# A change to a kernel

A Trainium2 kernel in raw Bass. Each change is traced through the code before it is run; then its result is given, and at the end why.

## The inputs

From the reference program:

~~~python
kernel_name = 'mk_cond_seq_d4_seqx_r4_2608f1'
~~~

The reference program's inputs, by name, type and shape:

~~~text
x: float32 [32, 64, 256]
cond_1024: float32 [32, 256]
mask_BxS_bf0: bool [32, 64]
L0_cond_w_adaln1: float32 [512, 256]
L0_cond_b_adaln1: float32 [512]
L0_cond_w_adaln2: float32 [512, 256]
L0_cond_b_adaln2: float32 [512]
L0_cond_wq: float32 [256, 256]
L0_cond_bq: float32 [256]
L0_cond_wk: float32 [256, 256]
L0_cond_bk: float32 [256]
L0_cond_wv: float32 [256, 256]
L0_cond_bv: float32 [256]
L0_cond_wo: float32 [256, 256]
L0_cond_bo: float32 [256]
L0_cond_w1: float32 [1024, 256]
L0_cond_b1: float32 [1024]
L0_cond_w2: float32 [256, 1024]
L0_cond_b2: float32 [256]
L1_cond_norm1_w: float32 [256]
L1_cond_norm1_b: float32 [256]
L1_cond_norm2_w: float32 [256]
L1_cond_norm2_b: float32 [256]
L1_cond_adaln1_W: float32 [256, 768]
L1_cond_adaln1_b: float32 [768]
L1_cond_adaln2_W: float32 [256, 768]
L1_cond_adaln2_b: float32 [768]
L1_cond_in_proj_W: float32 [256, 1024]
L1_cond_conv_w: float32 [512, 1, 4]
L1_cond_conv_b: float32 [512]
L1_cond_x_proj_W: float32 [512, 80]
L1_cond_dt_proj_W: float32 [16, 512]
L1_cond_dt_proj_b: float32 [512]
L1_cond_A_log: float32 [512, 32]
L1_cond_Dp: float32 [512]
L1_cond_out_proj_W: float32 [512, 256]
L1_cond_w1: float32 [256, 384]
L1_cond_w2: float32 [256, 384]
L1_cond_w3: float32 [384, 256]
L2_cond_Wqkv: float32 [256, 768]
L2_cond_Wproj: float32 [256, 256]
L2_cond_bproj: float32 [256]
L2_cond_W1: float32 [256, 1024]
L2_cond_b1: float32 [1024]
L2_cond_W2: float32 [1024, 256]
L2_cond_b2: float32 [256]
L2_cond_g1: float32 [256]
L2_cond_be1: float32 [256]
L2_cond_g2: float32 [256]
L2_cond_be2: float32 [256]
L2_cond_Wada: float32 [256, 1536]
L2_cond_bada: float32 [1536]
L3_cond_adaln_mamba_w: float32 [256, 768]
L3_cond_adaln_mamba_b: float32 [768]
L3_cond_adaln_mlp_w: float32 [256, 768]
L3_cond_adaln_mlp_b: float32 [768]
L3_cond_mlp_w1: float32 [256, 512]
L3_cond_mlp_w2: float32 [256, 512]
L3_cond_mlp_w3: float32 [512, 256]
L3_cond_fwd_in_w: float32 [256, 1024]
L3_cond_fwd_xproj_w: float32 [512, 640]
L3_cond_fwd_dt_bias: float32 [512]
L3_cond_fwd_A_log: float32 [512, 64]
L3_cond_fwd_D: float32 [512]
L3_cond_fwd_out_w: float32 [512, 256]
L3_cond_bwd_in_w: float32 [256, 1024]
L3_cond_bwd_xproj_w: float32 [512, 640]
L3_cond_bwd_dt_bias: float32 [512]
L3_cond_bwd_A_log: float32 [512, 64]
L3_cond_bwd_D: float32 [512]
L3_cond_bwd_out_w: float32 [512, 256]
~~~

## The kernel

This version passes the check below. Parts that the changes do not touch are left out, as marked.

~~~python
import itertools
from contextlib import ExitStack
import numpy as np
import concourse.bass as bass
from concourse import mybir
P = 128
D = 256
KC = D // P
BATCH, SEQ = 32, 64
TOKENS = BATCH * SEQ
T = 512
NBLK = TOKENS // T
BB = T // SEQ
PAIRS = BB // 2
TT = T // P
# ... lines 16 to 18 left out
DI = 512
DC = DI // P
SCALED = 3
# ... lines 22 to 61 left out
RUNS = 2 * NBLK
HIDDEN1 = 3
LOOKAHEAD = 3
RING = 4
DECAYS = {1: 6, 3: 7}
INPUTS = 3
MADE_HERE = 2
PREPARE = 10
def normalises(r):
# ... lines 71 to 76 stand in the diff
    if r >= 3 and r % 2:
        jobs += [("down1", DC, 3)]
    if r >= 1:
        jobs += [(f"ytb{j}", 1, 3) for j in range(DC)] + [(f"out{c}", DC, 3) for c in range(KC)]
    if run:
        jobs += [("z0", KC, 3), ("z1", KC, 3)]
    if normalises(r):
        jobs += [("mean", 1, 3)]
    if run:
        jobs += [("z2", KC, 3), ("z3", KC, 3 if closes(r) else 7)]
    if normalises(r) and r % 2:
        jobs += [("var", 1, 14)]
    if head:
        jobs += [("in0", KC, 3)]
    if closes(r):
        jobs += [("var", 1, 3)]
    if head:
        jobs += [("in1", KC, 3), ("in2", KC, 3), ("in3", KC, 3 if closes(r) else 12)]
    if closes(r):
        jobs += [(f"gate{j}", KC, 3) for j in range(DC - 1)] + [("gate3", KC, 11)]
        jobs += [(f"up{j}", KC, 3) for j in range(DC)]
    if head:
        jobs += [(f"dt{j}", DC, 3) for j in range(DC)] + [("bc", DC, 3 if closes(r) else 9)]
    if closes(r):
        jobs += [("down0", DC, 5)]
    if head:
        jobs += [("bt", 1, 3)] + [(f"dtx{t}", 1, 3) for t in range(TT)]
    return jobs
def pipe_jobs1(r):
    head, tail = r < RUNS - 1, r >= 2 and r % 2 == 0
    first, gated = r % 2 == 1 and head, r >= 3 and r % 2 == 1 or r == RUNS
    norms = tail or r % 2 == 1 and r > 0
    jobs = []
    if tail:
        jobs += [(f"ytb{j}", 1, 3) for j in range(DC)] + [(f"out{c}", DC, 3) for c in range(KC)]
# ... lines 112 to 137 left out
class Plan:
# ... lines 139 to 147 left out
    def read(self, name, later):
        return self.piece(name, self.at[name][1] - 1) + later
class Pipe:
    def __init__(self, states, together, jobs, stride, starts):
        self.states, self.together, self.jobs = states, together, jobs
# ... lines 153 to 160 left out
PIPES = {1: Pipe(32, 2, pipe_jobs1, 1, lambda r: 2 if r % 2 else 12 if r >= 2 else 28),
         3: Pipe(64, 1, pipe_jobs3, 2, lambda r: 2 if r >= 3 and r % 2 else 13 if r >= 1 else 3)}
SKIPS = (17, 19, 21, 23)
def pipe_steps1():
    pe, act, dve, pool = [], [], [], []
    for r in range(-1, RUNS + 1):
        head, tail = r < RUNS - 1, r >= 2 and r % 2 == 0
        first, gated = r % 2 == 1 and head, r >= 3 and r % 2 == 1 or r == RUNS
# ... lines 169 to 187 left out
        if gated:
            a += [f"gate{j}" for j in range(HIDDEN1)] + ([] if first else ["silu_g"])
        if not first:
            v += ups
        if r < RUNS and norms:
            a += ["var", "rstd"]
        if first:
# ... lines 195 to 208 left out
        for to, names in ((act, a), (dve, v), (pool, g)):
            to += [f"{n}@{r}" for n in names]
    return pe, act, dve, pool
def pipe_steps3():
    pe, act, dve, pool = [], [], [], []
    for r in range(-1, RUNS):
        run, head = 0 <= r < RUNS, r < RUNS - 1
        pe += [f"{job[0]}@{r}" for job in pipe_jobs3(r)]
        a, v, g = [], [], []
        if run:
            g += ["skip0", "skip1"]
        if r >= 1:
            a += ["yt"]
# ... lines 222 to 242 stand in the diff
        a += (["silu_x"] if head else []) + (["silu_z"] if run else [])
        if head:
            a += ["softplus", "bc", "bt", "dtx0", "dtx1"]
            v += [f"dt{j}" for j in range(DC)]
            g += ["product0", "product1"]
        if closes(r):
# ... lines 249 to 251 left out
        for to, names in ((act, a), (dve, v), (pool, g)):
            to += [f"{n}@{r}" for n in names]
# ... lines 254 to 257 left out
    pe += halves("ytb", "out", "mean", "var", "gate", "up", "down")
    act += halves("yt", "square") + by_half("var", "rstd") + halves("silu_g")
    dve += halves("yt", "ytb") + by_half("out", "x") + halves("mean", "normed", "up") + by_half("down", "end")
    pool += halves("scaled", "h")
# ... lines 262 to 334 left out
def build(nc, a, out, c_rows):
# ... lines 336 to 339 left out
    with ctx:
# ... lines 341 to 360 left out
        WC = sb("weights_c", [P, 15360])
        WORK = sb("work", [P, 21504])
        PS = ctx.enter_context(nc.psum_tensor("psum", [P, 8, T], f32))
        def region(base, at, *dims):
            n = int(np.prod(dims))
            v = base[:, at:at + n]
            if len(dims) == 1:
                return v
            names = "abcd"[:len(dims)]
            return v.rearrange(f"p ({' '.join(names)}) -> p {' '.join(names)}",
                               **{k: s for k, s in zip(names[1:], dims[1:])})
# ... lines 372 to 380 left out
        G = {0: region(WC, 6720, MLP // P, T), 2: region(WC, 9728, MLP // P, T)}
# ... lines 382 to 391 left out
        YT1 = lambda r: region(WORK, 19456, TT, DI) if r < RUNS else region(WC, 6720, TT, DI)
        SG1 = lambda r: region(WORK, 19456, HIDDEN1, T) if r < RUNS else region(WC, 6720, HIDDEN1, T)
        GLU1 = lambda r: region(WORK, 9216, HIDDEN1, T) if r < RUNS else region(WC, 13824, HIDDEN1, T)
        XDBL = region(WC, 6208, T)
        A1 = region(WC, 15168, DC, 32)
# ... lines 397 to 403 stand in the diff
                    ring=[region(WORK, 11264 + 2048 * i, T, DC) for i in range(RING)],
                    c=region(WA, 0, 2, 2, T), xs=XS1, soft=lambda r: SOFT1)}
        H3 = region(WA, 2048, KC, T)
        Z3, XS3 = region(WORK, 1024, DC, T), region(WORK, 3072, DC, T)
        SPENT = MOD[:, :, :, :, :].rearrange("p s k c b -> p (s k c b)")
        DA3 = [region(WORK, 14336 + o, T) for o in (0, 512, 1024, 1536)] + [region(WC, 5632, T), region(WC, 6144, T)]
        DA3 += [region(SPENT, 0, T)]
        YT3 = region(WA, 4096, TT, DI)
# ... lines 412 to 414 left out
        XC, SQ = region(SCR, 0, KC, T), region(SCR, 1024, KC, T)
        BCROW = region(WC, 14848, T)
        HALF = [slice(0, T // 2), slice(T // 2, T)]
        XC_L, SQ_L, RSTD_L = region(WORK, 5120, KC, T), region(WORK, 6144, KC, T), region(WORK, 7168, T)
        SG_L, GLU_L = region(WORK, 9216, DC, T), region(WORK, 11264, DC, T)
# ... lines 420 to 426 stand in the diff
            diagonal=region(WORK, 20992, 2, 2, P),
            decay=DA3,
            b=[region(WORK, 20480 + 256 * i, TT, 64) for i in range(2)],
            ring=[region(WORK, 16384, T, DC), region(WORK, 18432, T, DC),
                  region(WC, 9728, T, DC), region(WC, 11776, T, DC)],
            c=region(WA, 0, 2, 2, T), xs=XS3, soft=lambda r: SOFT3 if r >= 0 else SOFT3A)
        most = PIPES[3].states
# ... lines 434 to 437 left out
        NIL = region(WC, 14400, T)
# ... lines 439 to 444 left out
        W1 = dict(inp=region(WC, 0, KC, 2 * DI), bc=region(WC, 2048, DC, 80), dt=region(WC, 2368, DI),
                  out=region(WC, 2880, DC, D))
        WM1 = dict(w1=region(WC, 3904, KC, 384), w2=region(WC, 4672, KC, 384), w3=region(WC, 5440, HIDDEN1, D))
        W3 = dict(x=region(WC, 0, KC, DI), dt=region(WC, 1024, DC, DI), bc=region(WC, 3072, DC, P),
                  z=region(WC, 3584, KC, DI), out=region(WC, 4608, DC, D))
        WM3 = dict(w1=region(WC, 6656, KC, 512), w2=region(WC, 7680, KC, 512), w3=region(WC, 8704, 4, D))
        ADA, at = {}, 0
        for s in SITES:
            if s["w"] not in ADA:
                n = a[s["w"]].shape[1]
                if s is SITES[SITES_AHEAD]:
                    at = 11264
                ADA[s["w"]] = region(WC, at, KC, n)
                at += KC * n
        def vec(name, c):
            return ZERO[:, 0:1] if name is None else VEC[:, VCOL[name] + c:VCOL[name] + c + 1]
# ... lines 461 to 495 left out
        def _(sp):
            def load(dst, src, s):
                sp.dma_start(dst, src).then_inc(s, 16)
# ... lines 499 to 528 left out
            sp.dma_start(squares.rearrange("t (a n) c -> t a (n c)", n=TT),
                         NIL.unsqueeze(1).broadcast_to([P, most // TT, T])).then_inc(dma_nil, 16)
# ... lines 531 to 538 left out
            def c_row(l, r, rows):
                sp.wait_ge(pipe[l]["act"].semaphore, pipe[l]["act"].lead(f"bc@{r - 1}"))
                sp.dma_start(c_rows[r % 2, 0:PIPES[l].states, :], rows).then_inc(crow_out[l], 16)
# ... lines 542 to 579 left out
            sp.wait_ge(scan_sems[1]["prod_ready"], RUNS * PIPES[1].states)
# ... lines 581 to 643 left out
        def _(pe):
            def pipeline(l):
                pl, st, ss, buf = PIPES[l], pipe[l], scan_sems[l], AHEAD[l]
                mine = st["pe"]
                pe.wait_ge(dma_w[l], 16 * NW[l])
                def made(engine, name):
                    pe.wait_ge(st[engine].semaphore, st[engine].lead(name))
# ... lines 651 to 655 left out
                def first(wait):
                    return lambda k: wait() if k == 0 else None
# ... lines 658 to 664 left out
                    def product(name, readers, weights, moving, ready=None, rows=P):
                        bank = next(banks)
                        for k in range(len(moving)):
                            yield plan.piece(name, k)
                            if k == 0:
                                claim(bank, *readers)
                            if ready:
                                ready(k)
                            last = nc.tensor.matmul(PS[0:rows, bank, :], weights[k], moving[k],
                                                    start=(k == 0), stop=(k == len(moving) - 1))
                        last.then_inc(mine.sem(f"{name}@{r}"), 1)
# ... lines 676 to 685 left out
                def chunk(w, j):
                    return [w[:, k, j * P:(j + 1) * P] for k in range(w.shape[1])]
# ... lines 688 to 712 left out
                def beside1(r):
# ... lines 714 to 754 left out
                    if head:
                        for j in range(DC):
                            yield from product(f"dt{j}", [by("dve", f"dt{j}")], [W1["dt"][0:32, j * P:(j + 1) * P]],
                                               [XDBL[0:32, :]], first(lambda: made("act", f"bc@{r}")))
                    if gated:
                        for c in range(KC):
                            yield from product(f"down{c}", [by("dve", f"end{c}")], chunk(WM1["w3"], c),
                                               [GLU1(r)[:, k, :] for k in range(HIDDEN1)],
                                               lambda k: made("dve", f"up{k}@{r}"))
                    if 0 <= r and r % 2 == 0 and head:
                        for j in range(DC):
                            yield from product(f"z{j}", [by("dve", f"z{j}")], chunk(W1["inp"], DC + j), h)
                    if head:
                        yield from turn("bt", [by("act", "bt")], lambda: made("act", f"bc@{r}"),
                                        [XDBL[0:80, t * P:(t + 1) * P] for t in range(TT)], 80, 80)
                        yield from scaled_inputs(r, turn, by)
                def beside3(r):
                    product, turn, by = jobs_of(r)
                    run, head = 0 <= r < RUNS, r < RUNS - 1
                    nb = (r + 1) // 2 if r % 2 else r // 2 - 1
                    xs = [XS3[:, k, :] for k in range(DC)]
                    h = [H[:, k, :] for k in range(KC)]
                    h3 = [H3[:, k, :] for k in range(KC)]
                    def x_ready():
# ... lines 779 to 782 left out
                    def down(c, made_in):
                        yield from product(f"down{c}", [by("dve", f"end{c}")], chunk(WM3["w3"], c),
# ... lines 785 to 787 left out
                    if r >= 1:
                        yield from tail(r, product, turn, by, YT3, W3["out"],
                                        (lambda: pe.wait_ge(dma_wo, 16 * (r - 1))) if r >= 2 else None)
                    def average(name, reader, summed):
                        yield from product(name, [by("dve", reader)], [MEAN[:, :]], [SQ[:, 0, :]],
# ... lines 793 to 803 stand in the diff
                        yield from average("mean", "mean", "added")
                    if run:
                        yield from gates(2, 3)
                    if normalises(r) and r % 2:
                        yield from average("var", "normed", "squares")
                    if head:
                        yield from inputs(0)
                    if closes(r):
                        yield from average("var", "normed", "squares")
                    if head:
                        yield from inputs(1, 2, 3)
                    if closes(r):
                        for j in range(DC):
                            yield from product(f"gate{j}", [by("act", f"gate{j}")], chunk(WM3["w1"], j), h3,
                                               first(lambda: made("pool", f"h@{r}")))
                        for j in range(DC):
                            yield from product(f"up{j}", [by("dve", f"up{j}")], chunk(WM3["w2"], j), h3)
                    if head:
                        for j in range(DC):
                            yield from product(f"dt{j}", [by("dve", f"dt{j}")], chunk(W3["dt"], j), xs,
                                               first(lambda: made("act", f"silu_x@{r}")))
                        yield from product("bc", [by("act", "bc")], [W3["bc"][:, k, :] for k in range(DC)], xs)
                    if closes(r):
                        yield from down(0, r)
                    if head:
                        yield from turn("bt", [by("act", "bt")], lambda: made("act", f"bc@{r}"),
                                        [BCROW[0:64, t * P:(t + 1) * P] for t in range(TT)], 64, 64)
                        yield from scaled_inputs(r, turn, by)
                beside = beside1 if l == 1 else beside3
                def finish():
# ... lines 834 to 857 left out
                    for i in range(2):
                        made("dve", f"ytb_{i}")
                        products(f"out_{i}", (i,), [("dve", f"x_{i}")],
                                 [(chunk(W3["out"], c), [YG[:, k, HALF[i]] for k in range(DC)]) for c in range(KC)])
# ... lines 862 to 868 left out
                    for name, w, banks, reader in (("gate", "w1", ((6, 7), (0, 1)), ("act", "silu_g")),
                                                   ("up", "w2", ((2, 3), (4, 5)), ("dve", "up"))):
                        for i in range(2):
                            made("pool", f"h_{i}")
                            products(f"{name}_{i}", banks[i], [(reader[0], f"{reader[1]}_{i}")],
                                     [(chunk(WM3[w], j), [H3[:, k, HALF[i]] for k in range(KC)]) for j in range(DC)])
                    for i in range(2):
                        made("dve", f"up_{i}")
                        products(f"down_{i}", (6 + i,), [("dve", f"end_{i}")],
                                 [(chunk(WM3["w3"], c), [GLU_L[:, k, HALF[i]] for k in range(DC)]) for c in range(KC)])
                def scan_input(q):
                    s, j = divmod(q, DC)
                    r, n = divmod(s, pl.states)
                    bank = 4 + q % LOOKAHEAD
                    if j == 0:
                        if n == 0:
                            made("dve", f"dtx3@{r - 1}")
                        pe.wait_ge(ss["scaled_ready"], s + 1)
                        if n >= 2 * MADE_HERE and n % 2 == 0:
                            pe.wait_ge(diagonal_loaded[l][n // 2 % 2],
                                       16 * (r * (pl.states // 4 - MADE_HERE // 2) + n // 4 - MADE_HERE // 2 + 1))
# ... lines 890 to 897 stand in the diff
                    for t in range(scaled):
                        last = nc.tensor.transpose(PS[:, bank, t * P:(t + 1) * P],
                                                   buf["scaled"][s % INPUTS][t][:, j * P:(j + 1) * P], IDENT[:, :])
                    last.then_inc(ss["input_ready"], 1)
                def add_up(s, i):
                    r, n = divmod(s, pl.states)
                    begins, ends = s % (pl.states * pl.together) == 0, (s + 1) % (pl.states * pl.together) == 0
# ... lines 905 to 907 left out
                    if i == 0:
                        pe.wait_ge(ss["prod_ready"], s + 1)
                    flat = buf["ring"][s % RING].rearrange("p t j -> p (t j)")
# ... lines 911 to 915 left out
                    if i == TT - 1:
                        last.then_inc(ss["sum_done"], 1)
                def add_skip(r, i):
                    made("pool", f"skip{i // 2}@{r}")
                    flat = buf["dt"][(r + 1) % 2].rearrange("p j t -> p (j t)")
# ... lines 921 to 925 left out
                    if i == TT - 1:
                        last.then_inc(ss["skip_added"], 1)
# ... lines 928 to 954 left out
                def made(engine, name):
                    pe.wait_ge(st[engine].semaphore, st[engine].lead(name))
# ... lines 957 to 980 left out
                    def by(engine, name):
                        return st[engine].semaphore, st[engine].lead(f"{name}@{i}")
# ... lines 983 to 989 left out
                    def product(name, bank, reads, weights, moving, ready=None):
                        claim(bank, reads)
                        for k in range(len(moving)):
                            if ready:
                                ready(k)
                            last = nc.tensor.matmul(PS[:, bank, :], weights[k], moving[k],
                                                    start=(k == 0), stop=(k == len(moving) - 1))
                        last.then_inc(mine.sem(f"{name}@{i}"), 1)
# ... lines 998 to 1181 left out
        def _(act):
# ... lines 1183 to 1190 left out
            def pipeline(l):
                pl, st, ss, buf = PIPES[l], pipe[l], scan_sems[l], AHEAD[l]
                mine = st["act"]
                def made(engine, name):
                    act.wait_ge(st[engine].semaphore, st[engine].lead(name))
# ... lines 1196 to 1199 left out
                def copy_sums(r, yt, done):
                    yield 6
                    made("pe", f"dtx3@{r - 2}")
                    act.wait_ge(ss["sum_done"], r * pl.states)
# ... lines 1204 to 1206 left out
                def square(r, plan, done):
                    yield plan.read("mean", 5)
                    made("dve", f"mean@{r}")
                    f(SQ, XC, ACT.Square).then_inc(done("square"), 1)
                def deviation(r, plan, rstd, done):
                    yield plan.read("var", 2)
                    made("pe", f"var@{r}")
                    f(rstd, rstd, ACT.Ln, bias=EPSC[:, 0:1]).then_inc(done("var"), 1)
                    made("act", f"var@{r}")
                    f(rstd, rstd, ACT.Exp, scale=-0.5).then_inc(done("rstd"), 1)
# ... lines 1217 to 1229 left out
                def scaled_inputs(r, plan, bank, done):
                    for t in (0, 1):
                        yield plan.read(f"dtx{t}", 2)
                        made("pe", f"dtx{t}@{r}")
                        f(buf["dtx"][(r + 1) % 2][:, t, :], bank[f"dtx{t}"], ACT.Copy).then_inc(done(f"dtx{t}"), 1)
                def beside1(r):
# ... lines 1236 to 1256 left out
                    def added():
                        act.wait_ge(ss["skip_added"], r + 1)
# ... lines 1259 to 1268 left out
                    if r == RUNS:
                        yield from deviation(r, plan, bank["var"], done)
                    if gated:
                        for j in range(HIDDEN1):
                            yield plan.read(f"gate{j}", 2)
                            made("pe", f"gate{j}@{r}")
                            f(SG1(r)[:, j, :], bank[f"gate{j}"], ACT.Copy).then_inc(done(f"gate{j}"), 1)
                        if not norm1:
                            yield from gate(r, SG1(r), plan.read("gate2", 4), "gate2", "silu_g", done)
                    if r < RUNS and norms:
                        yield from deviation(r, plan, bank["var"], done)
                    if norm1:
                        yield from silu_x(plan.read("in3", 7), XS1, convolved)
# ... lines 1282 to 1284 left out
                    if 0 <= r and r % 2 == 0 and head:
                        yield from gate(r, Z1, plan.read("z3", 5), "z3", "silu_z", done, "dve")
                    if head:
                        yield plan.read("bt", 2)
# ... lines 1289 to 1293 left out
                        f(buf["b"][(r + 1) % 2], bank["bt"][:, 0:TT * 80].rearrange(
                            "p (t n) -> p t n", t=TT)[:, :, 16:48], ACT.Copy).then_inc(done("bt"), 1)
                        yield from scaled_inputs(r, plan, bank, done)
                def beside3(r):
                    plan, bank, done = jobs_of(r)
                    run, head = 0 <= r < RUNS, r < RUNS - 1
                    def copy(name, dst):
                        yield plan.read(name, 2)
                        made("pe", f"{name}@{r}")
# ... lines 1303 to 1311 stand in the diff
                        yield plan.read("gate3", 4)
                    else:
                        yield plan.read("in3" if head else "z3", 5)
                    tables(SILU)
                    if closes(r):
# ... lines 1317 to 1326 stand in the diff
                        yield from softplus(r, plan, done)
                        yield plan.read("bc", 2)
                        made("pe", f"bc@{r}")
                        if r >= 0:
                            act.wait_ge(crow_out[3], 16 * (r + 1))
                        f(BCROW, bank["bc"], ACT.Copy).then_inc(done("bc"), 1)
                        yield plan.read("bt", 2)
# ... lines 1334 to 1336 left out
                        f(buf["b"][(r + 1) % 2], bank["bt"][:, 0:TT * 64].rearrange("p (t n) -> p t n", t=TT),
# ... lines 1338 to 1340 left out
                def finish():
                    def done(name):
                        return mine.sem(name)
                    def bank_pair(first):
                        return PS[:, first:first + 2, :].rearrange("p b (j n) -> p (b j) n", n=T // 2)
                    act.wait_ge(ss["sum_done"], RUNS * pl.states)
# ... lines 1347 to 1360 left out
                def decay_of(q):
                    s, j = divmod(q, DC)
                    r, n = divmod(s, pl.states)
# ... lines 1364 to 1366 left out
                    if l == 3 and q == len(buf["decay"]) - 2:
                        act.wait_ge(steps[l - 1]["dve"].semaphore, steps[l - 1]["dve"].lead(f"end1@{NBLK}"))
                    if q >= DECAYS[l]:
                        act.wait_ge(ss["state_ready"], q - DECAYS[l] + 1)
                    seqs = buf["decay"][q % DECAYS[l]].rearrange("p (b s) -> p b s", s=SEQ)
                    dts = buf["dt"][r % 2][:, j, :].rearrange("p (b s) -> p b s", s=SEQ)
                    rate = A1[:, j, n:n + 1] if l == 1 else A3[:, r % 2, j, n:n + 1]
                    f(seqs[:, :, lo:lo + SEQ - 1], dts[:, :, lo:lo + SEQ - 1], ACT.Exp,
                      scale=rate).then_inc(ss["decay_ready"], 1)
                def scale_input(s, t):
                    r, n = divmod(s, pl.states)
                    if t == 0 and s >= INPUTS:
                        act.wait_ge(ss["input_ready"], (s - INPUTS + 1) * DC)
                    if n == 0:
                        if t == 0:
                            made("act", f"dtx1@{r - 1}")
                        if t == 2:
                            made("dve", f"dtx2@{r - 1}")
# ... lines 1385 to 1391 stand in the diff
                    if t < scaled:
                        last = f(buf["scaled"][s % INPUTS][t], buf["dtx"][r % 2][:, t, :], ACT.Copy, scale=weight)
                        if t == scaled - 1 and loaded:
                            last.then_inc(ss["scaled_ready"], 1)
                    elif not loaded:
                        f(buf["diagonal"][:, s // 2 % 2, s % 2, :], IDENT[:, :], ACT.Copy,
                          scale=weight).then_inc(ss["scaled_ready"], 1)
# ... lines 1399 to 1401 left out
                for q in range(-PREPARE, pl.scans):
# ... lines 1403 to 1406 left out
                    if q >= 0:
# ... lines 1408 to 1411 left out
                        while at is not None and (at <= step or step == pl.steps - 1):
# ... lines 1413 to 1419 left out
            def attention(l, following, preceding=None):
# ... lines 1421 to 1423 left out
                for i in range(-1 if l == 0 else 0, NBLK + 1):
                    now, mlp, nxt = 0 <= i < NBLK, i >= 1, i < NBLK
                    def made(engine, name):
                        act.wait_ge(st[engine].semaphore, st[engine].lead(f"{name}@{i}"))
# ... lines 1428 to 1441 left out
                    def square(name, centred, to):
                        made("dve", f"{name}_centred")
                        f(to, centred, ACT.Square).then_inc(done(f"{name}_square"), 1)
                    def rsqrt(name, bank, rstd):
                        made("pe", f"{name}_var")
                        f(rstd, PS[:, bank, :], ACT.Ln, bias=EPSC[:, 0:1]).then_inc(done(f"{name}_var"), 1)
                        made("act", f"{name}_var")
                        f(rstd, rstd, ACT.Exp, scale=-0.5).then_inc(done(f"{name}_rstd"), 1)
# ... lines 1450 to 1535 left out
        def _(dve):
# ... lines 1537 to 1541 left out
            def pipeline(l):
                pl, st, ss, buf = PIPES[l], pipe[l], scan_sems[l], AHEAD[l]
                mine = st["dve"]
                def made(engine, name):
                    dve.wait_ge(st[engine].semaphore, st[engine].lead(name))
# ... lines 1547 to 1552 left out
                def zero_first(q):
                    col = SEQ - 1 if q // pl.steps % 2 else 0
                    v.memset(by_sequence(buf["decay"][q % DECAYS[l]])[:, :, col:col + 1], 0.0).then_inc(ss["zeroed"], 1)
# ... lines 1556 to 1564 left out
                def tail(r, plan, bank, done, yt, z, z_made, b, between=()):
                    yield 9
                    made("pe", f"dtx3@{r - 2}")
                    dve.wait_ge(ss["sum_done"], r * pl.states)
# ... lines 1569 to 1572 left out
                    for i in range(TT):
# ... lines 1574 to 1577 left out
                        v.tensor_tensor(YG[:, :, tokens], by_chunk(bank[f"ytb{i}"]), z[:, :, tokens],
                                        ALU.mult).then_inc(done(f"ytb{i}"), 1)
# ... lines 1580 to 1591 left out
                    v.tensor_tensor(XC, XC, bank["var"].unsqueeze(1).broadcast_to([P, KC, T]),
                                    ALU.mult).then_inc(done("normed"), 1)
# ... lines 1594 to 1599 left out
                def scaled_inputs(r, plan, bank, done):
                    for t in (2, 3):
                        yield plan.read(f"dtx{t}", 3)
                        made("pe", f"dtx{t}@{r}")
                        v.tensor_copy(buf["dtx"][(r + 1) % 2][:, t, :], bank[f"dtx{t}"]).then_inc(done(f"dtx{t}"), 1)
                def convolve(r, plan, bank, done, j):
                    x = by_sequence(bank[f"in{j}"])
                    for shift in range(4):
# ... lines 1608 to 1611 left out
                        if shift == 0:
                            made("pe", f"in{j}@{r}")
                            if r >= 0:
                                dve.wait_ge(ss["skip_added"], r + 1)
# ... lines 1616 to 1620 left out
                        for d in (1, 0) if shift == 1 else (0, 1):
                            i = 2 * shift + d
                            made("dve", f"conv{j}_{ {2: 3, 3: 0, 5: 3}.get(i, i - 2) }@{r}")
                            to, plus = by_sequence(totals[d]), by_sequence(totals[0 if i == 3 else d])
# ... lines 1625 to 1628 left out
                def beside1(r):
# ... lines 1630 to 1642 left out
                    if mlp:
                        for j in range(HIDDEN1):
                            yield plan.read(f"up{j}", 3)
# ... lines 1646 to 1654 left out
                    if 0 <= r and r % 2 == 0 and head:
                        for j in range(DC):
                            yield plan.read(f"z{j}", 3)
                            made("pe", f"z{j}@{r}")
                            if r >= 2:
                                made("dve", f"ytb{TT - 1}@{r}")
                            v.tensor_copy(Z1[:, j, :], bank[f"z{j}"]).then_inc(done(f"z{j}"), 1)
                    if head:
                        yield from scaled_inputs(r, plan, bank, done)
                def beside3(r):
# ... lines 1665 to 1701 stand in the diff
                            made("pe", f"up{j}@{r}")
                            made("act", f"silu_g@{r}")
                            v.tensor_tensor(GLU3[:, j, :], SG3[:, j, :], bank[f"up{j}"],
                                            ALU.mult).then_inc(done(f"up{j}"), 1)
                    if head:
                        yield from rectify(r, plan, bank, done, f"L3_cond_{DIRS[(r + 1) % 2]}dt_bias")
                    if closes(r):
# ... lines 1709 to 1712 left out
                def finish():
# ... lines 1714 to 1718 left out
                    def bank_pair(first):
                        return PS[:, first:first + 2, :].rearrange("p b (j n) -> p (b j) n", n=T // 2)
# ... lines 1721 to 1729 left out
                    dve.wait_ge(ss["sum_done"], RUNS * pl.states)
# ... lines 1731 to 1764 left out
                for q in range(pl.scans):
                    s, j = divmod(q, DC)
                    r, step = divmod(q, pl.steps)
                    dve.wait_ge(ss["input_ready"], q + 1)
                    dve.wait_ge(ss["decay_ready"], q + 1)
                    if j == 0 and s >= RING:
                        dve.wait_ge(ss["sum_done"], s - RING + 1)
                    if step < DECAYS[l]:
                        dve.wait_ge(ss["zeroed"], r * DECAYS[l] + step + 1)
                    along = slice(None, None, -1) if r % 2 else slice(None)
                    v.tensor_tensor_scan(buf["ring"][s % RING][:, along, j], buf["decay"][q % DECAYS[l]][:, along],
                                         PS[:, 4 + q % LOOKAHEAD, along], 0.0, ALU.mult,
                                         ALU.add).then_inc(ss["state_ready"], 1)
                    soon = q + DECAYS[l] - 1
                    if q > 0 and soon < pl.scans and soon % pl.steps < DECAYS[l]:
                        dve.wait_ge(ss["state_ready"], q)
# ... lines 1781 to 1792 left out
            def attention(l, following, preceding=None):
# ... lines 1794 to 1829 left out
                for i in range(-1 if l == 0 else 0, NBLK + 1):
                    now, mlp, nxt = 0 <= i < NBLK, i >= 1, i < NBLK
                    upcoming = 2 * l if i + 1 < NBLK else 2 * l + 2
                    def made(engine, name, at=i):
                        dve.wait_ge(st[engine].semaphore, st[engine].lead(f"{name}@{at}"))
# ... lines 1835 to 1860 left out
                    def add_chunks(name, of, to):
                        v.tensor_tensor(to[:, 0, :], of[:, 0], of[:, 1], ALU.add).then_inc(done(name), 1)
# ... lines 1863 to 1982 left out
        def _(pool):
# ... lines 1984 to 1991 left out
            def pipeline(l):
                pl, st, ss, buf = PIPES[l], pipe[l], scan_sems[l], AHEAD[l]
                mine = st["pool"]
                halves = (slice(0, 2), slice(2, 4))
                def made(engine, name):
                    pool.wait_ge(st[engine].semaphore, st[engine].lead(name))
# ... lines 1998 to 2001 left out
                def skip(r, done):
                    at = VCOL["L1_cond_Dp" if l == 1 else f"L3_cond_{DIRS[r % 2]}D"]
                    for i in range(2):
# ... lines 2005 to 2007 left out
                        to = buf["dt"][(r + 1) % 2][:, 2 * i:2 * i + 2, :].rearrange("p j t -> p (j t)")
# ... lines 2009 to 2013 left out
                def norm(r, plan, done, site, to, nb, free, later=None):
# ... lines 2015 to 2023 left out
                    g.tensor_tensor(sequences(XC), sequences(XC), wide(site, SCALE, nb),
                                    ALU.mult).then_inc(done("scaled"), 1)
# ... lines 2026 to 2053 left out
                def beside3(r):
                    plan, run, head = pl.plans[r], 0 <= r < RUNS, r < RUNS - 1
# ... lines 2056 to 2058 left out
                    if run:
                        yield from skip(r, done)
                    if normalises(r):
                        if r % 2:
                            yield from norm(r, plan, done, 6, H, nb, f"z3@{r}" if run else None, "z3")
                        else:
                            yield from norm(r, plan, done, 7, H3, nb, f"up3@{r - 2}" if r >= 4 else None)
                    if head:
                        for i in range(2):
                            yield plan.read("dt3", 9 + 4 * i)
                            multiply(r, i, done)
                beside = beside1 if l == 1 else beside3
                def finish():
                    def modulate(name, to, of, kind, op, i):
                        b = (NBLK - 1) * BB
                        mod = MOD[:, 7, kind, :, b + i * BB // 2:b + (i + 1) * BB // 2]
                        g.tensor_tensor(sequences(to[:, :, HALF[i]]), sequences(of[:, :, HALF[i]]),
                                        mod.unsqueeze(3).broadcast_to([P, KC, BB // 2, SEQ]),
                                        op).then_inc(mine.sem(f"{name}_{i}"), 1)
                    for i in range(2):
                        made("act", f"square_{i}")
                        modulate("scaled", XC_L, XC_L, SCALE, ALU.mult, i)
# ... lines 2081 to 2083 left out
                def fourth_chunk(s):
                    r, n = divmod(s, pl.states)
                    if n < INPUTS:
                        made("act", f"bt@{r - 1}")
                        made("dve", f"dtx3@{r - 1}")
                    if s >= INPUTS:
                        pool.wait_ge(ss["input_ready"], (s - INPUTS + 1) * DC)
                    g.tensor_tensor(buf["scaled"][s % INPUTS][SCALED], buf["dtx"][r % 2][:, SCALED, :],
                                    buf["b"][r % 2][:, SCALED, n:n + 1].broadcast_to([P, DI]),
# ... lines 2093 to 2106 stand in the diff
                    g.tensor_tensor(state, state, row.unsqueeze(2).broadcast_to([P, T, DC]),
                                    ALU.mult).then_inc(ss["prod_ready"], 1)
                    r, n = divmod(s, pl.states)
                    if n == 0:
                        work = beside(r)
                        at = next(work)
                    while at is not None and (at <= DC * (n + 1) or n == pl.states - 1):
# ... lines 2114 to 2129 left out
                    def made(engine, name):
                        pool.wait_ge(st[engine].semaphore, st[engine].lead(f"{name}@{i}"))
# ... lines 2132 to 2204 left out
~~~

## The check

Each version is built for the chip and then run in the instruction-level simulator with its race detector on. The run must end, and the outputs must be finite and agree with the reference within bounds. A version can fail by a data race, a semaphore race, a deadlock, NaN or inf, wrong values, a read of memory that it has not written, or a refusal by the build. The simulator fills memory that was never written with NaN and refuses most reads of bytes that still belong to an earlier tile.

## Change 1, to the kernel above

~~~diff
--- before.py
+++ after.py
@@ -71,6 +71,8 @@
     return r % 2 == 1 and 0 < r < RUNS - 1 or closes(r)
 def closes(r):
     return 2 <= r < RUNS and r % 2 == 0
+def copier(r, name):
+    return "act" if name[0] == "z" or r >= 0 and not closes(r) else "dve"
 def pipe_jobs3(r):
     run, head = 0 <= r < RUNS, r < RUNS - 1
     jobs = []
@@ -222,21 +224,24 @@
             v += ["yt"] + (["down1", "end1"] if r >= 3 and r % 2 else [])
             v += [f"ytb{j}" for j in range(DC)] + ["out0", "x0", "out1", "x1"]
         if run:
-            v += ["z0", "z1"]
+            a += ["z0", "z1"]
         if normalises(r):
-            a += ["square", "var", "rstd"]
+            a += ["square"]
             v += ["mean"]
             g += ["added", "squares", "scaled", "h"]
         if run:
-            v += ["z2", "z3"]
+            a += ["z2", "z3"]
+        if normalises(r):
+            a += ["var", "rstd"]
         if normalises(r) and r % 2:
             v += ["normed"]
+        to = a if copier(r, "in") == "act" else v
         if head:
-            v += ["in0"]
+            to += ["in0"]
         if closes(r):
             v += ["normed"]
         if head:
-            v += ["in1", "in2", "in3"]
+            to += ["in1", "in2", "in3"]
         if closes(r):
             a += [f"gate{j}" for j in range(DC)] + ["silu_g"]
             v += [f"up{j}" for j in range(DC)]
@@ -397,7 +402,7 @@
         AHEAD = {
             1: dict(dt=(region(WORK, 7168, DC, T), region(WA, 4096, DC, T)),
                     dtx=(region(WORK, 9216, TT, DI), region(WA, 2048, TT, DI)),
-                    by_pool=None, scaled=[[region(WC, 6720 + 1536 * i + 512 * t, DI) for t in range(SCALED)] for i in range(INPUTS)],
+                    by_pool=lambda s: False, scaled=[[region(WC, 6720 + 1536 * i + 512 * t, DI) for t in range(SCALED)] for i in range(INPUTS)],
                     diagonal=region(WC, 14400, 2, 2, P),
                     decay=[region(WC, 11328 + 512 * i, T) for i in range(DECAYS[1])],
                     b=[region(WC, 14912 + 128 * i, TT, 32) for i in range(2)],
@@ -420,7 +425,7 @@
         AHEAD[3] = dict(
             dt=(region(WORK, 5120, DC, T), region(WORK, 7168, DC, T)),
             dtx=(region(WORK, 9216, TT, DI), region(WA, 2048, TT, DI)),
-            by_pool=0,
+            by_pool=lambda s: s % INPUTS != 1,
             scaled=[[region(WORK, 11264 + o, DI) for o in (0, 512, 1024)] + [region(SPENT, T, DI)],
                     [region(WORK, 11264 + o, DI) for o in (1536, 2048, 2560)],
                     [region(WORK, 0, DI), region(WORK, 512, DI), region(WC, 13824, DI), region(WC, 14336, DI)]],
@@ -793,11 +798,12 @@
                                            first(lambda: made("pool", f"{summed}@{r}")))
                     def gates(*chunks):
                         for j in chunks:
-                            yield from product(f"z{j}", [by("dve", f"z{j}")], chunk(W3["z"], j), h,
+                            yield from product(f"z{j}", [by(copier(r, "z"), f"z{j}")], chunk(W3["z"], j), h,
                                                first(lambda: pe.wait_ge(dma_wz, 16 * r)) if r > 0 else None)
                     def inputs(*chunks):
                         for j in chunks:
-                            yield from product(f"in{j}", [by("dve", f"in{j}")], chunk(W3["x"], j), h, first(x_ready))
+                            yield from product(f"in{j}", [by(copier(r, "in"), f"in{j}")], chunk(W3["x"], j), h,
+                                               first(x_ready))
                     if run:
                         yield from gates(0, 1)
                     if normalises(r):
@@ -890,8 +896,8 @@
                     if q >= LOOKAHEAD:
                         pe.wait_ge(ss["state_ready"], q - LOOKAHEAD + 1)
                     scaled = len(buf["scaled"][s % INPUTS])
-                    if j == 0 and s % INPUTS == buf["by_pool"]:
-                        pe.wait_ge(ss["fourth_ready"], s // INPUTS + 1)
+                    if j == 0 and buf["by_pool"](s):
+                        pe.wait_ge(ss["fourth_ready"], len([k for k in range(s + 1) if buf["by_pool"](k)]))
                     if scaled == SCALED:
                         nc.tensor.matmul(PS[:, bank, SCALED * P:T], buf["dtx"][r % 2][:, SCALED, j * P:(j + 1) * P],
                                          buf["diagonal"][:, s // 2 % 2, s % 2, :], start=True, stop=True)
@@ -1303,9 +1309,22 @@
                         f(dst, bank[name], ACT.Copy).then_inc(done(name), 1)
                     if r >= 1:
                         yield from copy_sums(r, YT3, done)
+                    def gates(*chunks):
+                        for j in chunks:
+                            if r >= 1:
+                                made("dve", f"ytb{TT - 1}@{r}")
+                            yield from copy(f"z{j}", Z3[:, j, :])
+                    if run:
+                        yield from gates(0, 1)
                     if normalises(r):
                         yield from square(r, plan, done)
+                    if run:
+                        yield from gates(2, 3)
+                    if normalises(r):
                         yield from deviation(r, plan, bank["var"], done)
+                    if head and copier(r, "in") == "act":
+                        for j in range(DC):
+                            yield from copy(f"in{j}", XS3[:, j, :])
                     if closes(r):
                         for j in range(DC):
                             yield from copy(f"gate{j}", SG3[:, j, :])
@@ -1317,10 +1336,10 @@
                         made("act", f"gate3@{r}")
                         f(SG3, SG3, ACT.Silu).then_inc(done("silu_g"), 1)
                     if head:
-                        made("dve", f"in3@{r}")
+                        made(copier(r, "in"), f"in3@{r}")
                         f(XS3, XS3, ACT.Silu).then_inc(done("silu_x"), 1)
                     if run:
-                        made("dve", f"z3@{r}")
+                        made(copier(r, "z"), f"z3@{r}")
                         f(Z3, Z3, ACT.Silu).then_inc(done("silu_z"), 1)
                     tables(EXP_LN)
                     if head:
@@ -1385,7 +1404,7 @@
                     weight = buf["b"][r % 2][:, t, n:n + 1]
                     scaled = len(buf["scaled"][s % INPUTS])
                     loaded = n >= 2 * MADE_HERE or scaled == TT
-                    if s % INPUTS == buf["by_pool"]:
+                    if buf["by_pool"](s):
                         scaled = SCALED
                     if n < INPUTS and t == SCALED and scaled == TT:
                         made("dve", f"dtx3@{r - 1}")
@@ -1665,37 +1684,27 @@
                     plan, bank, done = jobs_of(r)
                     run, head = 0 <= r < RUNS, r < RUNS - 1
                     nb = (r + 1) // 2 if r % 2 else r // 2 - 1
-                    def copy(name, dst, free=None):
+                    def copy(name, dst):
                         yield plan.read(name, 3)
                         made("pe", f"{name}@{r}")
-                        if free:
-                            made("dve", free)
                         v.tensor_copy(dst, bank[name]).then_inc(done(name), 1)
                     def close(c, b):
                         yield from gated(r, plan, bank, done, f"down{c}", f"end{c}", c, b, 7)
                     if r >= 1:
                         yield from tail(r, plan, bank, done, YT3, Z3, f"silu_z@{r - 1}", (r - 1) // 2,
                                         close(1, r // 2 - 1) if r >= 3 and r % 2 else ())
-                    def gates(*chunks):
-                        for j in chunks:
-                            yield from copy(f"z{j}", Z3[:, j, :], f"ytb{TT - 1}@{r}" if r >= 1 else None)
                     def inputs(*chunks):
-                        for j in chunks:
-                            yield from copy(f"in{j}", XS3[:, j, :])
-                    if run:
-                        yield from gates(0, 1)
+                        if head and copier(r, "in") == "dve":
+                            for j in chunks:
+                                yield from copy(f"in{j}", XS3[:, j, :])
                     if normalises(r):
                         yield from centre(r, plan, bank, done, nb)
-                    if run:
-                        yield from gates(2, 3)
                     if normalises(r) and r % 2:
                         yield from normed(r, plan, bank, done)
-                    if head:
-                        yield from inputs(0)
+                    yield from inputs(0)
                     if closes(r):
                         yield from normed(r, plan, bank, done)
-                    if head:
-                        yield from inputs(1, 2, 3)
+                    yield from inputs(1, 2, 3)
                     if closes(r):
                         for j in range(DC):
                             yield plan.read(f"up{j}", 3)
@@ -2093,14 +2102,16 @@
                                     ALU.mult).then_inc(ss["fourth_ready"], 1)
                 yield from beside(-1)
                 yield
-                if buf["by_pool"] is not None:
+                if buf["by_pool"](0):
                     pool.wait_ge(steps[l - 1]["dve"].semaphore, steps[l - 1]["dve"].lead(f"end1@{NBLK}"))
-                    fourth_chunk(buf["by_pool"])
+                for s in range(INPUTS):
+                    if buf["by_pool"](s):
+                        fourth_chunk(s)
                 for s in range(RUNS * pl.states):
                     if s % 2 == 0:
                         pool.wait_ge(c_loaded[l][s // 2 % 2], 16 * (s // 4 + 1))
                     pool.wait_ge(ss["state_ready"], s * DC + DC)
-                    if s % INPUTS == buf["by_pool"] and s + INPUTS < RUNS * pl.states:
+                    if s + INPUTS < RUNS * pl.states and buf["by_pool"](s + INPUTS):
                         fourth_chunk(s + INPUTS)
                     state = buf["ring"][s % RING]
                     row = buf["c"][:, s // 2 % 2, s % 2, :]
~~~

### Trace

1. The hunks in order.
   - `copier(r, name)` is new: "act" for z, "act" for in when r>=0 and not `closes(r)`, else "dve".
   - `pipe_steps3`: z0..z3 move to `a`, in0..in3 go to `a` or `v`, and var/rstd move after z3.
   - `by_pool` becomes a predicate: always False for layer 1, `s % INPUTS != 1` for layer 3.
   - PE: the `by(...)` readers of z and in follow `copier`, and `fourth_ready` is counted by predicate.
   - Act `beside3`: new copies into Z3 and XS3, with silu waits redirected.
   - Act `scale_input`: takes the predicate.
   - DVE `beside3`: loses the z copies and some of the in copies.
   - Pool: makes the fourth chunk of slots 0 and 2.

2. `copier` by run, with RUNS=8.
   - r=-1: in goes to dve.
   - r=0,1,3,5: act.
   - r=2,4,6: dve.
   - r=7: no head, so no in jobs.
   - z is always on act.
   - The variable `to` is rebound each run before use, and the later `for to, names` loop does not reuse the old value.

3. Does the lead list match the emitted order on act?
   - List: yt, z0, z1, square, z2, z3, var, rstd, in0..in3, gates, silu_x, silu_z.
   - Code: `copy_sums`, `gates(0, 1)`, `square`, `gates(2, 3)`, `deviation`, the in copies, then gates.
   - These are equal.
   - DVE for closes: mean, in0, normed, in1..3 in both. For odd normalising runs: mean, normed, with no in copies.
   - At r=-1 the guard `head and copier(r, "in") == "dve"` admits all four. The counts agree.

4. Can Z3 be overwritten while DVE still multiplies by it?
   - The act copy runs `made("dve", f"ytb{TT - 1}@{r}")` for r>=1. That is the last ytb increment, and it is the wait the removed DVE copy carried as `free`.
   - At r=0 there is no earlier tail.
   - `silu_z` waits on `made(copier(r, "z"), f"z3@{r}")`, its own semaphore, before the in-place Silu.
   - The next tail still waits on `silu_z@{r - 1}`. Closed.

5. XS3 written by act: are its readers finished?
   - The old DVE copy waited only on PE `in{j}@r`, and the act copy makes the same wait.
   - PE's in0 comes after its own dt and bc of r-1 and after `x_ready`, whose body is left out. The ordering comes from PE in both versions.
   - `silu_x` waits for in3 on the engine that copied it.

6. PSUM banks: each product calls `claim(bank, *readers)`, and the readers now name act for z and for act's in copies. A reuse therefore waits for the engine that actually reads. Act reading PSUM and writing SBUF with Copy is legal.

7. Does act, which prepares decays ahead, stall PE into a cycle?
   - Act copies at `plan.read(name, 2)`, with job gaps of at least 3 for z and in.
   - The gate jobs already pair a gap of 3 with an act copy at +2, and the dtx0/dtx1 jobs do likewise.
   - The wait on ytb3@r concerns an earlier job, finished in an earlier DVE step, and act has already issued decays beyond that step.
   - z2's copy stands behind square, which waits on dve mean. Mean depends on pool and PE jobs earlier than z2. No cycle appears.

8. `fourth_ready` counts.
   - Pool's prologue for layer 3 makes s=0, then s=2. The loop at s=0 makes 3, at s=2 makes 5, at s=3 makes 6; at s=1 the predicate at 4 is False.
   - The order is 0,2,3,5,6.
   - PE waits 1 at s=0, 2 at s=2, 3 at s=3, 4 at s=5, matching the k-th increment exactly.
   - The last is s=511: 511%3=1, no wait. s=510 is made at pool s=507. The bound `s + INPUTS < RUNS * pl.states` holds.
   - Layer 1: False everywhere, no wait and no chunk.

9. Slot 2 in `scale_input`.
   - `len` is 4, so `loaded` is True before `scaled = SCALED`. At t=2 act increments `scaled_ready`; at t=3 neither branch runs.
   - One increment per s remains.
   - The act wait on dtx3 falls away, but pool's `fourth_chunk` makes it for n<3, along with act `bt@{r - 1}`.
   - Slot 1 has length 3 and keeps its diagonal path.

10. Bytes of slot 2's fourth chunk: `region(WC, 14336, DI)`, columns 14336..14848.
    - They overlap NIL (14400..14912), layer 1's diagonal, the end of its sixth decay buffer (13888..14400), and GLU1 of the last run.
    - Act wrote these bytes before; now pool does. Are the old users ordered before pool?
    - Pool waits for layer 2's `end1@NBLK`, for bt@-1 from act and for dtx3@-1. bt@-1 follows act's BCROW write at 14848, which also overlaps NIL.
    - The `dma_nil` wait itself is left out. The chain through act carries its order.
    - WAR on reuse: `input_ready` at (s-2)*4 covers the transposes of s-3. PE's `fourth_ready` wait covers RAW.

11. dtx and b reuse: does pool still read them when the next-but-one run overwrites them? PE consumed every pool chunk via `fourth_ready` before its later bt and dtx jobs, and the writers wait on those jobs. Ordered.

12. Deadlock at run ends: pool blocks early for bt and dtx3 of the run in progress.
    - s=65 is made at pool s=62 (n=62), s=128 at 125 (n=61), s=320 at 317 (n=61).
    - The old predicate already met n=61 through s=192 at 189 (after r=2) and s=384 at 381 (after r=5).
    - r=4 has r=2's job list. r=1 starts at 13, while r=5 starts at 2 but has the extra down1 of DC pieces, so about the same end by the visible stride and gap.
    - r=0 has fewer jobs and waits at n=62. The exact piece formula is left out; the printed lists put no new run later than one already served.

13. Weighing: the riskiest new access is pool's first write at WC 14336, closed by `made("act", f"bt@{r - 1}")` together with the end1 wait. Second is pool's earlier blocking near n=61, matched by runs 2 and 5. No fault follows from the printed lines. The forecast is a pass, with the remaining doubt in the hidden waits.

Verdict before the run: it passes the check (chance of passing: 80 in 100).

### Result

The version deadlocked.

~~~text
DeadlockException: Deadlock detected!
simulate(): machine quiescent with 7 timeline(s) still parked — deadlock:
  Core 0: DVE waits for ACT, ACT waits for DVE.
  Core 0: DVE is stuck at I-52869 (TensorScalarPtr, kernel.py:1784): decay_ready3 (Sem172) is 270 and must be >= 271. ACT I-41460 (Activation, kernel.py:1393) would add 1, but comes 1 instruction after I-41459, where ACT is stuck; 1777 more instructions would add to it.
  Core 0: ACT is stuck at I-41459 (EventSemaphore, just before kernel.py:1393): dve_pipe3 (Sem141) is 17 and must be >= 21. DVE I-52879 (TensorTensor, kernel.py:1597) would add 1, but comes 6 instructions after I-52869, where DVE is stuck; 163 more instructions would add to it.
  Core 0: SP is stuck at I-800 (DMACopy, kernel.py:553): prod_ready3 (Sem174) is 67 and must be >= 68. PL I-60455 (TensorTensor, kernel.py:2118) would add 1, but PL is stuck at it; 444 more instructions would add to it.
  Core 0: PL is stuck at I-60455 (TensorTensor, kernel.py:2118): state_ready3 (Sem173) is 270 and must be >= 272. DVE I-52869 (TensorScalarPtr, kernel.py:1784) would add 1, but DVE is stuck at it; 1777 more instructions would add to it.
  Core 0: PE is stuck at I-17779 (EventSemaphore, just before kernel.py:905): scaled_ready3 (Sem169) is 68 and must be >= 69. ACT I-41464 (Activation, kernel.py:1412) would add 1, but comes 4 instructions after I-41459, where ACT is stuck; 443 more instructions would add to it.
~~~

## Trying a fix

DVE's scan at line 1784 needs `decay_ready3` 271, but ACT, one instruction before the Exp at line 1393 that adds it, waits for `dve_pipe3` 21 while it is 17. The four missing increments match `ytb0` to `ytb3` of run 1. Scan 270 is run 1, step 14, and DVE reaches those multiplies only after it. In ACT's new `gates`, `made("dve", f"ytb{TT - 1}@{r}")` stands before `copy`, whose first act is `yield plan.read(name, 2)`. The generator therefore emits the wait as soon as `copy_sums` ends, in front of further decays. The removed DVE `copy` waited on `free` after its yield. A repair can yield until `z{j}` is due before waiting. Doing so inside `gates` touches no other copy. SP, PL and PE only follow.

~~~diff
--- before.py
+++ after.py
@@ -1312,4 +1312,5 @@
                     def gates(*chunks):
                         for j in chunks:
+                            yield plan.read(f"z{j}", 2)
                             if r >= 1:
                                 made("dve", f"ytb{TT - 1}@{r}")
~~~

The wait now comes at the scheduled read of `z0`, after both `out` jobs in PE's list, so the decays that DVE needs to reach `ytb3` are already issued. `copy` yields the same position again, which the `at <= step` loop should pass at once. No increment or count changes. The remaining risk is a fault hidden until now, in pool's chunks near run ends or in the bytes of slot 2; the visible waits favour a pass. Chance of passing: 82 in 100.

The patched version passed the check.

The run confirms that the hoisted wait was the fault and that nothing else in the change fails the check; the patched version was not run on a chip. The patch cures it: the guard on `Z3` stays and is met when `z{j}` is due. That the needed decays are out by then, and that the repeated position passes at once, rested on left-out driver lines. No other printed place shows the slip.

## Why change 1 failed

The deciding rule is in the code: a generator runs until its next yield, so whatever stands before that yield joins the engine's stream at the previous position. Here that position is `yield 6` in `copy_sums`, while by `starts` the jobs of run 1 begin at 13.

In the kernel before the change DVE made the copy, with `made("dve", free)` after its yield, and the multiplies stood earlier in DVE's own stream.

A chip would likely hang too (not run): the Trainium skill's page on debugging hangs names unsatisfiable semaphore waits as a cause.

The trace in hindsight. Step 7 went wrong: "The wait on ytb3@r concerns an earlier job, finished in an earlier DVE step, and act has already issued decays beyond that step." It took the wait to happen at z0's step, as the copy does, without checking where act's generator is resumed. Set beside `starts` giving 13 for r=1 and DVE's tail at `yield 9`, a wait met right after `yield 6` falls before DVE can have done ytb3.

Step 4 checked that the wait guards Z3, which it does, but not when it is issued. Step 3 compared only the order of names, and such a comparison cannot show a wait hoisted past decays. The counts in step 8 recount correctly. Step 13 ranked other places as the risk, and the patched version passed with both of them unchanged. Its sentence "No fault follows from the printed lines." rests on step 7 and falls with it, since the diff prints the wait in front of the copy's yield.

To carry over. When a wait is put into a step generator, as here where a guarded copy moves to another engine, check on which side of the `yield` the wait stands. A wait issued before the yield can block the decays that its own producer needs.
